# A change to a kernel

A Trainium2 kernel in Tile. Each change is traced through the code before it is run; then its result is given, and at the end why.

## The inputs

From the reference program:

~~~python
kernel_name = 'mk_flamingo_gated_d2_seqx_r2_d0c4ad'
~~~

The reference program's inputs, by name, type and shape:

~~~text
x: float32 [4, 1024, 1024]
ctx_2048: float32 [4, 1024, 1024]
g_xattn: float32 [2]
g_ffn: float32 [2]
L0_ffn_weight: float32 [1024, 1024]
L0_ffn_norm_weight: float32 [1024]
L1_ffn_router_w: float32 [1024, 8]
L1_ffn_Wa: float32 [8, 1024, 128]
L1_ffn_Wb: float32 [8, 128, 1024]
~~~

## The kernel

This version passes the check below. Parts that the changes do not touch are left out, as marked.

~~~python
import math
from contextlib import ExitStack
import concourse.bass as bass
import concourse.tile as tile
from concourse import bass_isa, mybir
from concourse.ap import dram_disjoint_views
from concourse.masks import make_identity, make_upper_triangular
from concourse._compat import with_exitstack
F32 = mybir.dt.float32
BF16 = mybir.dt.bfloat16
I32 = mybir.dt.int32
U32 = mybir.dt.uint32
AF = mybir.ActivationFunctionType
ALU = mybir.AluOpType
AX = mybir.AxisListType
RED = bass_isa.ReduceOp
PSUM = bass.MemoryType.PSUM
DRAM = bass.MemoryType.DRAM
P = 128
D = 1024
NB = D // P
HALF = 512
NE = 8
TOP_K = 2
NC = 2 * NE
# ... lines 26 to 28 left out
W_COL, K_COL, B_COL, XW = D, D + 2, D + 3, D + 4
# ... lines 30 to 32 left out
W_EPS = 1e-6
# ... lines 34 to 56 left out
):
    nc = tc.nc
    B, S, _ = x.shape
    NT = B * S // P
    TPB = S // P
    xr = x.rearrange("b (t p) d -> (b t) p d", p=P)
    mr = media.rearrange("b (t p) d -> (b t) p d", p=P)
    vr = values.rearrange("(t p) d -> t p d", p=P)
    const = ctx.enter_context(tc.tile_pool(name="const", bufs=1))
    small = ctx.enter_context(tc.tile_pool(name="small", bufs=3))
    dram = ctx.enter_context(tc.tile_pool(name="dram", bufs=1, space=DRAM))
    ident = const.tile([P, P], F32, name="ident")
    make_identity(nc, ident)
# ... lines 70 to 73 left out
    half_c = const.tile([P, 1], F32, name="half_c")
    nc.gpsimd.memset(half_c, 0.5)
    halves_c = const.tile([P, NB], F32, name="halves_c")
# ... lines 77 to 85 left out
    wb_sb = const.tile([P, NE, D], F32, name="wb_sb")
    gamma_sb = wb_sb[:, NE // 2, :]
    nc.sync.dma_start(gamma_sb, gamma.partition_broadcast(P))
    mean_all = const.tile([P, NT], F32, name="mean_all")
    a_all = const.tile([P, NT], F32, name="a_all")
    amax_all = const.tile([P, NT], F32, name="amax_all")
    flat16 = wb_sb.rearrange("p e d -> p (e d)").bitcast(BF16)
    w0T = flat16[:, 0 : NB * D].rearrange("p (k d) -> p k d", k=NB)
    q16, qT16 = (flat16[:, i * D : (i + 1) * D] for i in (12, 13))
    w_scale = const.tile([P, 1], F32, name="w_scale")
    NTOK = NT * P
# ... lines 97 to 101 left out
    EARLY = 12
    assert EARLY <= ((NT - LATE) * P - (NE - 1) * (P - 1)) // P
# ... lines 104 to 107 left out
    x1_dram = [dram.tile([P, D], F32, name=f"x1_{t}", tag=f"x1_{t}") for t in range(NT)]
    def power(dst, src, exponent):
        nc.gpsimd.tensor_tensor(dst, src, exponent, ALU.pow)
# ... lines 111 to 123 left out
    def normalize(dst, src, mv, rstd, name, scale=1.0):
        if scale != 1.0:
            k = small.tile([P, 1], F32, tag="lnk", name=f"lnk_{name}")
            nc.vector.tensor_scalar(k, rstd, scale, None, ALU.mult)
        else:
            k = rstd
        nb = small.tile([P, 1], F32, tag="lnb", name=f"lnb_{name}")
        nc.vector.tensor_scalar(nb, mv[:, 0:1], k, -1.0, ALU.mult, ALU.mult)
        nc.scalar.activation(dst, src, AF.Identity, bias=nb, scale=k)
    def cols(k):
        return slice(k * P, (k + 1) * P)
    with ExitStack() as s1:
        w1 = s1.enter_context(tc.tile_pool(name="w1", bufs=2))
        wqp = s1.enter_context(tc.tile_pool(name="wqp", bufs=4))
        ps_t = s1.enter_context(tc.tile_pool(name="ps_t", bufs=2, space=PSUM))
# ... lines 139 to 146 stand in the diff
            return wb_sb[:, 7, :]
        class Fp8:
            def tiny(self, name):
                return small.tile(
                    [P, NB], F32, tag=f"{name}{self.name[0]}", name=f"{name}_{self.name}"
# ... lines 152 to 164 stand in the diff
                            FP8_FLOOR, ALU.mult, ALU.max,
                        )
                    for k in range(NB):
                        nc.vector.scalar_tensor_tensor(
                            y[:, cols(k)], src[:, cols(k)], up[:, k : k + 1],
                            k16[:, cols(k)], ALU.mult, ALU.add,
                        )
                self.q = w1.tile([P, D], BF16, tag=f"q{name[0]}", name=f"q8_{name}")
# ... lines 173 to 179 stand in the diff
                            self.y[:, cols(k)], src[:, cols(k)], AF.Copy, scale=scale[:, k : k + 1]
                        )
                    else:
                        nc.scalar.activation(
                            self.y[:, cols(k)], src[:, cols(k)], AF.Identity,
                            bias=bias[:, k : k + 1], scale=scale[:, k : k + 1],
# ... lines 186 to 203 stand in the diff
                nc.vector.tensor_reduce(
# ... lines 205 to 215 stand in the diff
                if not self.scaled:
                    self.lift = self.tiny("lift")
                    nc.vector.tensor_scalar(self.lift, self.up, FP8_LIFT, None, ALU.mult)
                self.down = self.tiny("down")
                nc.gpsimd.tensor_scalar(self.down, safe, 1.0 / FP8_MAX, None, ALU.mult)
            def magnitude(self):
                self.size = w1.tile([P, D], BF16, tag="sizew", name=f"size_{self.name}")
                nc.scalar.activation(self.size, self.c, AF.Abs)
            def scale(self):
                self.spread_out(self.c, self.up)
            def round(self):
                if self.scaled:
                    self.add(self.size, self.y)
                else:
# ... lines 230 to 238 stand in the diff
            def load(self):
                self.x = w1.tile([P, D], F32, tag="x", name=f"x_{self.t}", bufs=6)
                nc.sync.dma_start(self.x, xr[self.t])
            def sum(self):
                self.tot = small.tile([P, 1], F32, tag="tota", name=f"tot_a{self.t}")
                nc.scalar.activation(junk(), self.x, AF.Copy, accum_out=self.tot)
            def mean(self):
                self.mu = small.tile([P, 1], F32, tag="mua", name=f"mu_a{self.t}")
# ... lines 247 to 253 stand in the diff
            def variance(self):
                ve = small.tile([P, 1], F32, tag="vea", name=f"ve_a{self.t}")
                nc.vector.tensor_scalar(ve, self.tot2, 1.0 / D, LN_EPS, ALU.mult, ALU.add)
                self.rstd = small.tile([P, 1], F32, tag="rstda", name=f"rstd_a{self.t}")
                power(self.rstd, ve, neg_half)
            def range(self):
                sqmax = self.tiny("sqmax")
                nc.vector.tensor_reduce(
                    sqmax, self.sq.rearrange("p (b k) -> p b k", k=P), AX.X, ALU.max
                )
                self.amax = self.tiny("amax")
                power(self.amax, sqmax, halves_c)
                nc.gpsimd.tensor_scalar(
                    self.amax, self.amax, self.rstd, ACT_EPS, ALU.mult, ALU.max
                )
            def scales(self):
                inv = self.tiny("inv")
                nc.vector.reciprocal(inv, self.amax)
                self.up, self.off, self.down = (self.tiny(n) for n in ("up", "off", "down"))
                nc.gpsimd.tensor_scalar(self.up, inv, FP8_MAX, self.rstd, ALU.mult, ALU.mult)
                nc.gpsimd.tensor_scalar(self.off, self.up, self.mu, -1.0, ALU.mult, ALU.mult)
                nc.gpsimd.tensor_scalar(self.down, self.amax, 1.0 / FP8_MAX, None, ALU.mult)
            def scale(self):
                self.spread_out(self.x, self.up, self.off)
            def round(self):
                self.add(self.size, self.y)
            def restore(self):
                self.hd = w1.tile([P, NB, P], F32, tag="hd", name=f"hd_{self.t}")
                self.dequantize(self.hd)
            def transpose(self):
                self.pt = []
                for g in range(2):
                    pt = ps_t.tile([P, 4, P], F32, tag="pt", name=f"ptx_{self.t}_{g}")
                    for j in range(4):
                        nc.tensor.transpose(pt[:, j, :], self.hd[:, 4 * g + j, :], ident)
                    self.pt.append(pt)
            def take(self):
                self.hT = w1.tile([P, NB, P], F32, tag="hT", name=f"hT_{self.t}")
                for g in range(2):
                    nc.scalar.copy(self.hT[:, 4 * g : 4 * g + 4, :], self.pt[g])
            def product(self, hf):
                if hf == 0:
                    self.pm = ps_m.tile([P, D], F32, tag="mm", name=f"mm_{self.t}")
                wq = wqs[self.t // TPB, hf]
                for k in range(NB):
                    nc.tensor.matmul(
                        self.pm[:, hf * HALF : (hf + 1) * HALF], self.hT[:, k, :], wq[:, k, :],
                        start=(k == 0), stop=(k == NB - 1),
                    )
            def residual(self):
                t = self.t
                self.x1 = w1.tile([P, D], F32, tag="x1", name=f"x1s_{t}")
                tot = small.tile([P, 1], F32, tag="totr", name=f"tot_r{t}")
                nc.vector.scalar_tensor_tensor(
                    self.x1, self.pm, tg_x0, self.x, ALU.mult, ALU.add, accum_out=tot
                )
# ... lines 310 to 318 stand in the diff
                )
            def factor(self):
                t = self.t
                va = small.tile([P, 1], F32, tag="va", name=f"va_{t}")
                nc.vector.tensor_scalar(
                    va, self.tot3, (1.0 + RMS_EPS) / D, RMS_EPS * LN_EPS, ALU.mult, ALU.add
                )
                power(a_all[:, t : t + 1], va, neg_half)
            def extreme(self):
                t, a = self.t, a_all[:, self.t : self.t + 1]
                um = small.tile([P, 1], F32, tag="um", name=f"um_{t}")
                nc.vector.tensor_tensor_reduce(
                    wb_sb[:, 5, :], self.sq1, gamma_2, 1.0, 0.0, ALU.mult, ALU.max, um
# ... lines 332 to 339 stand in the diff
        def load_linear(hf):
            w = wqp.tile([P, NH, D], F32, tag="wq", name=f"w0_{hf}")
            nc.sync.dma_start(
                w, w_t[hf * HALF : (hf + 1) * HALF, :].rearrange("(j p) o -> p j o", p=P)
            )
            raw.extend(w[:, j, :] for j in range(NH))
        def ternary_sum(j):
            nc.scalar.activation(junk(), raw[j], AF.Abs, accum_out=part[:, j : j + 1])
        def ternary_scale():
            tot = small.tile([P, 1], F32, tag="wtot", name="wtot", bufs=1)
            nc.vector.tensor_reduce(tot, part, AX.X, ALU.add)
            tot_all = small.tile([P, 1], F32, tag="wtota", name="wtota", bufs=1)
            nc.gpsimd.partition_all_reduce(tot_all, tot, P, RED.add)
            nc.vector.tensor_scalar(
                w_scale, tot_all, 1.0 / (D * D), SCALE_EPS, ALU.mult, ALU.max
            )
            nc.vector.reciprocal(w_inv, w_scale)
        def ternary_block(j):
            w = raw[j]
            nc.vector.tensor_scalar(w, w, w_inv, 1.0, ALU.mult, ALU.min)
            nc.vector.tensor_scalar(w, w, -1.0, MAGIC, ALU.max, ALU.add)
            nc.scalar.activation(w0T[:, j, :], w, AF.Identity, bias=neg_magic)
        rows = [Rows(t) for t in range(NT)]
# ... lines 363 to 481 stand in the diff
            rows[NT - 1].extreme()
    rowmax = small.tile([P, 1], F32, tag="rowmax", name="rowmax", bufs=1)
    nc.vector.tensor_reduce(rowmax, amax_all, AX.X, ALU.max)
    power(rowmax, rowmax, half_c)
    a_scale = const.tile([P, 1], F32, name="a_scale")
    nc.gpsimd.partition_all_reduce(a_scale, rowmax, P, RED.max)
    nc.vector.tensor_scalar(a_scale, a_scale, SCALE_EPS, None, ALU.max)
    to_q = const.tile([P, 1], F32, name="to_q")
    nc.vector.reciprocal(to_q, a_scale)
    nc.vector.tensor_scalar(to_q, to_q, QP, None, ALU.mult)
    aq_all = const.tile([P, NT], F32, name="aq_all")
    nc.vector.tensor_scalar(aq_all, a_all, to_q, None, ALU.mult)
    f0_scale = const.tile([P, 1], F32, name="f0_scale")
    nc.vector.tensor_scalar(f0_scale, a_scale, 1.0 / QP, w_scale, ALU.mult, ALU.mult)
    nc.vector.tensor_tensor(f0_scale, f0_scale, tg_f0, ALU.mult)
    before = const.tile([P, P], BF16, name="before")
    make_upper_triangular(nc, before, float(APART), diag=False)
# ... lines 499 to 505 left out
    token = const.tile([P, NT], I32, name="token")
    nc.gpsimd.iota(token, pattern=[[P, NT]], base=0, channel_multiplier=1)
    seen = const.tile([P, NC], BF16, name="seen")
    nc.gpsimd.memset(seen, 0.0)
    wts = ctx.enter_context(tc.tile_pool(name="wts", bufs=1))
    wa_sb = wts.tile([P, NE, NB, P], F32, name="wa_sb")
    wr_sb = wts.tile([P, NB, NE], F32, name="wr_sb")
    eT_x = wts.tile([P, 2 * 4, XW], F32, name="eT_x")
    eT_all = [
        eT_x[:, 4 * i : 4 * i + 4, :].rearrange("p i m -> p (i m)")[:, 0 : 4 * D].rearrange(
            "p (i k j) -> p i k j", i=4, k=NB
# ... lines 517 to 519 left out
    w2 = ctx.enter_context(tc.tile_pool(name="w2", bufs=2))
    ps_s = ctx.enter_context(tc.tile_pool(name="ps_s", bufs=2, space=PSUM))
    ps_t = ctx.enter_context(tc.tile_pool(name="ps_t2", bufs=1, space=PSUM))
    ps_v = ctx.enter_context(tc.tile_pool(name="ps_v", bufs=2, space=PSUM))
    ps_a = ctx.enter_context(tc.tile_pool(name="ps_a", bufs=1, space=PSUM))
# ... lines 525 to 529 left out
    zero = w2.tile([P, XW], F32, tag="x", name="zero", bufs=6)
# ... lines 531 to 535 left out
    def late(t):
        return int(t >= NT - LATE)
    xs, kvs, qs, vTs = {}, {}, {}, {}
    def load_rows(t):
        xs[t] = w2.tile([P, XW], F32, tag="x", name=f"y_{t}", bufs=6)
        nc.sync.dma_start(xs[t][:, 0:D], x1_dram[t])
    def load_keys(t):
        kvs[t] = w2.tile([P, D], F32, tag="kv", name=f"kv_{t}")
        nc.sync.dma_start(kvs[t], mr[t])
    def load_values(t):
        vTs[t] = w2.tile([P, NB, P], F32, tag="vT", name=f"vT_{t}")
# ... lines 547 to 551 left out
    def halves(hf):
        return slice(hf * HALF, (hf + 1) * HALF)
    class BitLinear:
        def __init__(self, t):
            self.t, self.x = t, xs[t][:, 0:D]
        def scale(self):
            t = self.t
            self.u = wb_sb[:, 5, :]
            nc.vector.scalar_tensor_tensor(
                self.u, self.x, mean_all[:, t : t + 1], gamma_sb, ALU.subtract, ALU.mult
            )
# ... lines 563 to 571 left out
        def transpose(self):
            self.pt = ps_t.tile([P, NB, P], BF16, tag="pt", name=f"ptq_{self.t}")
            for k in range(NB):
                nc.tensor.transpose(self.pt[:, k, :], self.q[:, k * P : (k + 1) * P], ident16)
            self.qT = qT16.rearrange("p (k j) -> p k j", k=NB)
            nc.scalar.copy(self.qT, self.pt)
        def product(self, hf):
            cols = halves(hf)
            po = ps_a.tile([P, HALF], F32, tag="acc", name=f"f0_{self.t}_{hf}")
            for k in range(NB):
                nc.tensor.matmul(
                    po, self.qT[:, k, :], w0T[:, k, cols],
                    start=(k == 0), stop=(k == NB - 1),
                )
            self.po = po
        def add(self, hf):
            cols = halves(hf)
            nc.vector.scalar_tensor_tensor(
                self.x[:, cols], self.po, f0_scale, self.x[:, cols], ALU.mult, ALU.add
# ... lines 591 to 600 left out
        def queries(self):
            t = self.t
            qs[t] = w2.tile([P, D], F32, tag="q", name=f"q_{t}")
            nc.scalar.activation(qs[t], self.x, AF.Identity, bias=self.nb, scale=self.k)
    class Softmax:
        def __init__(self, t, mb):
            self.t, self.mb, self.name = t, mb, f"{t}_{mb}"
        def scores(self):
# ... lines 609 to 616 left out
            nc.vector.tensor_reduce(nmax, sc, AX.X, ALU.max, negate=True)
            self.rden = small.tile([P, 1], F32, tag="rden", name=f"rden_{self.name}")
            self.e = w2.tile([P, D], F32, tag="e", name=f"e_{self.name}", bufs=3)
# ... lines 620 to 623 left out
        def weights(self):
            nc.scalar.activation(self.e, self.e, AF.Copy, scale=self.rden)
        def turn(self):
            t, hf, j = self.t, self.mb // 4, self.mb % 4
            if j == 0:
                sq = w2.tile([P, 4, XW], F32, tag="sq", name=f"sq_{t}_{hf}")
                sqs[t] = sq.rearrange("p i m -> p (i m)")[:, 0 : 4 * D].rearrange(
                    "p (q k j b) -> p q k j b", q=4, k=NB, j=4
                )
            sq = sqs[t]
            nc.vector.transpose(
                sq[:, :, :, j, :], self.e.rearrange("p (k q a) -> p q k a", k=NB, q=4)
            )
            if j == 3:
                eT = eT_all[hf]
                for i in range(4):
                    for q in range(4):
                        nc.sync.dma_start(
                            eT[32 * q : 32 * q + 32, i, :, :],
                            sq[32 * i : 32 * i + 32, q, :, :, :].rearrange(
# ... lines 644 to 646 left out
                eTs[t, hf] = eT
        def cross(self):
            t, j = self.t, self.mb % 4
            if j == 0:
                eT = w2.tile([P, 4, XW], F32, tag="sq", name=f"eT_{t}")
                eTs[t, 1] = eT.rearrange("p i m -> p (i m)")[:, 0 : 4 * D].rearrange(
                    "p (k m) -> p k m", k=NB
                )
            eT = eTs[t, 1].rearrange("p k (j m) -> p k j m", j=4)
            pts = [
                pool.tile([P, 4, P], F32, tag=tag, name=f"pt_e_{self.name}_{tag}")
                for pool, tag in ((ps_t, "pt"), (ps_a, "acc"))
            ]
            for g, pt in enumerate(pts):
                for i in range(4):
                    k = 4 * g + i
                    nc.tensor.transpose(pt[:, i, :], self.e[:, k * P : (k + 1) * P], ident)
            nc.scalar.copy(eT[:, 0:4, j, :], pts[0])
            nc.vector.tensor_copy(eT[:, 4:8, j, :], pts[1])
    def crossed(t, mb):
        return t == NT - 1 and mb >= 4
    sqs, eTs, avs = {}, {}, {}
    def attend(t, hf, piece):
        if piece == 0:
            avs[t] = ps_v.tile([P, HALF], F32, tag="av", name=f"av_{t}_{hf}")
        eT, po = eTs[t, hf], avs[t]
        for k in (2 * piece, 2 * piece + 1):
            if crossed(t, 4 * hf):
# ... lines 675 to 678 left out
            nc.tensor.matmul(
                out_ap, vTs[t][:, k, :], weights, start=(k == 0), stop=(k == NB - 1)
            )
    def attended(t, hf):
        cols, x = halves(hf), xs[t]
        nc.vector.scalar_tensor_tensor(
            x[:, cols], avs[t], tg_x1, x[:, cols], ALU.mult, ALU.add
        )
    class Route:
        def __init__(self, t):
            self.t, self.x = t, xs[t]
        def moments(self):
# ... lines 691 to 700 left out
            power(self.nrm, self.nrm, half_c)
# ... lines 702 to 704 left out
        def normalize(self):
# ... lines 706 to 708 left out
            self.h = w2.tile([P, D], F32, tag="h", name=f"hm_{t}", bufs=1)
            nc.scalar.activation(
                self.h, self.x[:, 0:D], AF.Identity, bias=nb, scale=self.rstd
            )
        def transpose(self, g):
            if g == 0:
                self.hT = w2.tile([P, NB, P], F32, tag="mT", name=f"hmT_{self.t}", bufs=1)
            self.pt = ps_t.tile([P, 4, P], F32, tag="pt", name=f"pt_hmT_{self.t}_{g}")
            for j in range(4):
                k = 4 * g + j
                nc.tensor.transpose(
                    self.pt[:, j, :], self.h[:, k * P : (k + 1) * P], ident
                )
        def take(self, g):
            nc.scalar.copy(self.hT[:, 4 * g : 4 * g + 4, :], self.pt)
        def logits(self):
            self.pr = ps_a.tile([P, NE], F32, tag="acc", name=f"pr_{self.t}")
            for k in range(NB):
                nc.tensor.matmul(
                    self.pr, self.hT[:, k, :], wr_sb[:, k, :],
                    start=(k == 0), stop=(k == NB - 1),
                )
        def softmax(self):
# ... lines 732 to 736 left out
            nc.vector.tensor_reduce(lmax, lg, AX.X, ALU.max, negate=True)
# ... lines 738 to 740 left out
        def choose(self):
# ... lines 742 to 744 left out
            top = small.tile([P, 8], F32, tag="top", name=f"top_{t}")
            nc.vector.max(top, pe)
            idx = small.tile([P, 8], U32, tag="idx", name=f"idx_{t}")
            nc.vector.max_index(idx, top, pe)
# ... lines 749 to 751 left out
            nc.vector.tensor_tensor(wsum, top[:, 0:1], top[:, 1:2], ALU.add)
            nc.vector.reciprocal(wsum, wsum)
            rw = small.tile([P, 3], F32, tag="rw", name=f"rw_{t}")
            nc.vector.tensor_scalar(rw[:, 0:2], top[:, 0:2], wsum, tg_f1, ALU.mult, ALU.mult)
            nc.vector.tensor_scalar(rw[:, 2:3], top[:, 0:1], wsum, tg_f1, ALU.mult, ALU.mult)
# ... lines 757 to 778 left out
        def count(self):
            self.pk = ps_t.tile([P, NC], F32, tag="pt", name=f"pk_{self.t}")
            nc.tensor.matmul(self.pk, steps16, seen, start=True, stop=False)
            nc.tensor.matmul(self.pk, before, self.oh, start=False, stop=True)
        def enlist(self):
            t = self.t
            ahead = small.tile([P, NC], F32, tag="ahead", name=f"ahead_{t}")
            nc.vector.tensor_tensor(ahead, self.pk, self.oh, ALU.mult)
            nc.vector.tensor_tensor(seen, seen, self.oh, ALU.add)
            rank = small.tile([P, TOP_K], F32, tag="rank", name=f"rank_{t}")
            nc.vector.tensor_reduce(
                rank, ahead.rearrange("p (i e) -> p i e", i=TOP_K), AX.X, ALU.add
            )
            self.slot = small.tile([P, TOP_K], I32, tag="slot", name=f"slot_{t}")
# ... lines 793 to 804 left out
    def step(t, mb, before):
        now = Softmax(t, mb) if 0 <= t < NT else None
        lin, lin2 = lins.get(t + 1), lins.get(t + 2)
        done = t - 1 if 0 < t <= NT else None
# ... lines 809 to 825 left out
        elif mb == 1:
            if lin:
                lin.product(1)
# ... lines 829 to 832 left out
            if lin2:
                lin2.scale()
        elif mb == 2:
# ... lines 836 to 841 left out
        elif mb == 3:
# ... lines 843 to 847 left out
        elif mb == 4:
# ... lines 849 to 852 left out
        elif mb == 5:
# ... lines 854 to 858 left out
        elif mb == 6:
            if route:
                route.choose()
        elif mb == 7:
# ... lines 863 to 872 left out
        elif mb == 5 and lin2:
            lin2.transpose()
        elif mb == 6 and lin2:
            lin2.product(0)
        if before and crossed(before.t, before.mb):
            before.cross()
        if mb == 0 and 0 <= t < NT:
            load_values(t)
        if mb == 2 and t + 3 < NT:
            load_rows(t + 3)
            lins[t + 3] = BitLinear(t + 3)
        if mb == 3 and 0 <= t + 1 < NT:
# ... lines 885 to 887 left out
        elif mb == 4 and 0 < t <= NE:
            load_expert(t - 1)
        return now
    plans = ctx.enter_context(tc.tile_pool(name="plans", bufs=1))
# ... lines 892 to 907 left out
    class Plan:
# ... lines 909 to 912 left out
        def tile(self, name, rows, cols=1, dtype=F32):
            tag = f"{name}_{self.name}" if name in ("idx", "experts", "taken") else name
            return plans.tile([rows, cols], dtype, tag=tag, name=f"{name}_{self.name}")
        def measure(self):
# ... lines 917 to 922 left out
            nc.vector.tensor_scalar(u, u, MAGIC, MAGIC, ALU.add, ALU.subtract)
            if e:
                nc.vector.tensor_tensor(u[0 : e.nc, :], u[0 : e.nc, :], e.taken, ALU.subtract)
# ... lines 926 to 928 left out
        def place(self):
# ... lines 930 to 936 left out
            nc.vector.tensor_tensor(starts, ends, self.units, ALU.subtract)
            self.vals = self.tile("vals", n, 2)
            nc.vector.memset(self.vals[:, 1:2], 1.0)
            nc.vector.tensor_scalar(
                self.vals[:, 0:1], row_f[0:n, :], float(LIST), starts, ALU.mult, ALU.subtract
# ... lines 942 to 946 left out
            self.of = self.tile("of", n, self.n)
# ... lines 948 to 951 left out
            if not e:
# ... lines 953 to 955 left out
                nc.vector.tensor_scalar(
                    self.taken, ends, float(self.n), first, ALU.min, ALU.subtract
                )
        def find(self):
# ... lines 960 to 966 left out
            nc.vector.tensor_scalar(rest, row_f[0:m, :], float(NROW), None, ALU.subtract)
# ... lines 968 to 970 left out
            rows = self.tile("rows", m, dtype=I32)
            nc.vector.tensor_scalar(rows, rows_f, float(NROW), None, ALU.add)
            self.lists = w2.tile([P, P * APART], I32, tag="h", name=f"lists_{self.name}", bufs=1)
            src = list_dram if self.earlier else lists[0]
            nc.gpsimd.indirect_dma_start(
                self.lists[0:m, :], None, src[:, :], bass.IndirectOffsetOnAxis(ap=rows[:, :1], axis=0)
            )
        def list(self):
            m = self.n
            lists_f = w2.tile([P, P], F32, tag="mT", name=f"lists_f_{self.name}", bufs=1)
# ... lines 981 to 984 left out
            pl = ps_t.tile([P, m], F32, tag="pt", name=f"pl_{self.name}")
            nc.tensor.transpose(pl, lists_f, ident[0:m, 0:m])
# ... lines 987 to 992 left out
    class Unit:
# ... lines 994 to 998 left out
        def gather(self):
# ... lines 1000 to 1002 left out
            elif j < 10:
# ... lines 1004 to 1006 left out
            if place is None:
                place = w2.tile([P, XW], F32, tag="x", name=f"xg_{s}", bufs=6)
            self.x, self.to = place, place[:, 0:D]
            src = x3_parts[0][0 : (NT - LATE) * P] if self.plan is early else x3_dram
# ... lines 1011 to 1024 left out
        def normalize(self):
            self.h = w2.tile([P, D], F32, tag="kv", name=f"hg_{self.s}")
            nc.scalar.activation(
                self.h, self.x[:, 0:D], AF.Identity,
                bias=self.x[:, B_COL : B_COL + 1], scale=self.x[:, K_COL : K_COL + 1],
            )
        def transpose(self):
            s = self.s
            self.hT = w2.tile([P, NB, P], F32, tag="q", name=f"hgT_{s}")
            if self.plan is early:
                pt = ps_s.tile([P, NB, P], F32, tag="sc", name=f"pt_hg_{s}")
                pts = [pt[:, 0:4, :], pt[:, 4:8, :]]
            else:
                pts = [
                    pool.tile([P, 4, P], F32, tag=tag, name=f"pt_hg_{s}_{tag}")
                    for pool, tag in ((ps_t, "pt"), (ps_a, "acc"))
                ]
            for k in range(NB):
                nc.tensor.transpose(
                    pts[k // 4][:, k % 4, :], self.h[:, k * P : (k + 1) * P], ident
                )
            for g, pt in enumerate(pts):
                nc.scalar.copy(self.hT[:, 4 * g : 4 * g + 4, :], pt)
        def choose(self):
# ... lines 1049 to 1052 left out
            self.wa = arena["w"][:, self.s % 2, 0:D].rearrange("p (k r) -> p k r", k=NB)
# ... lines 1054 to 1058 left out
        def fetch(self):
            nc.vector.tensor_copy(
                self.wb, wb_sb[:, bass.ds(self.e, 1), :].rearrange("p o d -> p (o d)")
            )
        def down(self):
            s = self.s
            po = ps_v.tile([P, P], F32, tag="av", name=f"dn_{s}")
            for k in range(NB):
                nc.tensor.matmul(
                    po, self.wa[:, k, :], self.hT[:, k, :],
                    start=(k == 0), stop=(k == NB - 1),
# ... lines 1070 to 1072 left out
        def up(self):
            po = ps_s.tile([P, D], F32, tag="sc", name=f"up_{self.s}")
            for hf in range(2):
                nc.tensor.matmul(
                    po[:, halves(hf)], self.yT, self.wb[:, halves(hf)], start=True, stop=True
                )
            self.po = po
        def finish(self):
            s, i = self.s, self.i
            o = w2.tile([P, D], F32, tag="e", name=f"og_{s}", bufs=3)
# ... lines 1083 to 1091 left out
    def tail(before):
        t = NT - 1
        listed, last = routes[t - 2], routes[t - 1]
        before.cross()
        for name in ("w", "x"):
            arena[name] = w2.tile([P, 4, XW], F32, tag="sq", name=f"arena_{name}")
# ... lines 1098 to 1101 left out
        last.moments()
# ... lines 1103 to 1107 left out
        last.normalize()
# ... lines 1109 to 1111 left out
        last.transpose(0)
        last.take(0)
        attend(t, 0, 3)
        last.transpose(1)
        last.take(1)
        attended(t, 0)
        attend(t, 1, 0)
        last.logits()
# ... lines 1120 to 1122 left out
        last.softmax()
# ... lines 1124 to 1127 left out
        last.choose()
        us[6].gather()
        attend(t, 1, 3)
        last.classify()
# ... lines 1132 to 1135 left out
        last.count()
        last.enlist()
        last.send()
        us[1].transpose()
        us[0].down()
        routes[t].normalize()
        us[2].normalize()
    def hooks(s):
        h = [nothing] * 4
        r = routes[NT - 1]
        if s == 0:
            h[3] = lambda: (r.transpose(0), r.take(0))
        elif s == 1:
            h[1] = lambda: (r.transpose(1), r.take(1))
            h[3] = r.logits
        elif s == 2:
# ... lines 1152 to 1154 left out
        elif s == 3:
            h[1] = lambda: (r.count(), r.enlist(), r.send())
            h[2] = rest.measure
        elif s == 4:
            h[1] = rest.place
            h[3] = rest.find
        elif s == 6:
# ... lines 1162 to 1166 left out
    with tc.manual_schedule(engines=ORDERED):
        for t in range(-2, NT):
            for mb in range(NB):
                if t == NT - 1 and mb == 4:
                    early.find()
                now = step(t, mb, now)
                e = (t - NT + 2) * NB + mb - 3
                if 0 <= e < NE:
                    nc.sync.dma_start(wb_sb[:, e, :], wb[e])
                if t == NT - 1:
                    if mb == 2:
                        early.measure()
                    elif mb == 3:
                        early.place()
                    elif mb == 6:
# ... lines 1182 to 1186 left out
        for s, u in enumerate(us):
            begin, first, second, end = hooks(s)
            begin()
            ahead = min(s + 7, EARLY) if s < 7 else min(s + 14, done + 2)
            for a in us[done:ahead]:
                a.gather()
            done = max(done, min(ahead, NU))
# ... lines 1194 to 1197 left out
            if s + 1 < NU:
                us[s + 1].down()
# ... lines 1200 to 1216 left out
def kernel(**inputs):
# ... lines 1218 to 1223 left out
    m = _np.asarray(inputs["ctx_2048"]).reshape(-1, P, NB, P)
# ... lines 1225 to 1243 left out
~~~

## The check

Each version is built for the chip and then run in the instruction-level simulator with its race detector on. The run must end, and the outputs must be finite and agree with the reference within bounds. A version can fail by a data race, a semaphore race, a deadlock, NaN or inf, wrong values, a read of memory that it has not written, or a refusal by the build. The simulator fills memory that was never written with NaN and refuses most reads of bytes that still belong to an earlier tile. Tile gives a tile its slot at its first write; tiles of one tag take their slots in the order in which the code first writes them, while other ready work may be reordered; a deadlock over slots is found when the kernel is built.

## Change 1, to the kernel above

~~~diff
--- before.py
+++ after.py
@@ -139,8 +139,8 @@
         ps_m = s1.enter_context(tc.tile_pool(name="ps_m", bufs=3, space=PSUM))
         gamma_2 = wb_sb[:, 6, :]
         nc.scalar.activation(gamma_2, gamma_sb, AF.Square)
-        warm = small.tile([P, 1], F32, tag="warm", name="warm", bufs=1)
-        nc.gpsimd.partition_all_reduce(warm, half_c, P, RED.max)
+        ones_8 = w1.tile([NB, P], F32, tag="ones_8", name="ones_8", bufs=1)
+        nc.gpsimd.memset(ones_8, 1.0)
         wqs = {}
         NH = HALF // P
         def junk():
@@ -152,13 +152,13 @@
                 )
             def add(self, sizes, src, up=None):
                 name = self.name
-                k16 = w1.tile([P, D], BF16, tag="k16", name=f"k16_{name}")
+                k16 = w1.tile([P, D], BF16, tag="k16", name=f"k16_{name}", bufs=1)
                 if up is None:
                     nc.vector.tensor_scalar(k16, sizes, FP8_LIFT, FP8_FLOOR, ALU.mult, ALU.max)
                     y = src
                     nc.vector.tensor_tensor(y, src, k16, ALU.add)
                 else:
-                    y = w1.tile([P, D], F32, tag="y", name=f"y8_{name}")
+                    y = w1.tile([P, D], F32, tag="yw", name=f"y8_{name}")
                     for k in range(NB):
                         nc.vector.tensor_scalar(
                             k16[:, cols(k)], sizes[:, cols(k)], self.lift[:, k : k + 1],
@@ -173,7 +173,7 @@
                 nc.vector.tensor_tensor(self.q, y, k16, ALU.subtract)
             def spread_out(self, src, scale, bias=None):
                 name = self.name
-                self.y = w1.tile([P, D], F32, tag="y", name=f"y8_{name}")
+                self.y = w1.tile([P, D], F32, tag=f"y{name[0]}", name=f"y8_{name}", bufs=1 + (name[0] == "w"))
                 for k in range(NB):
                     if bias is None:
                         nc.scalar.activation(
@@ -186,18 +186,23 @@
                         )
                 self.size = w1.tile([P, D], BF16, tag=f"size{name[0]}", name=f"size_{name}")
                 nc.scalar.activation(self.size, self.y, AF.Abs)
-            def dequantize(self, dst):
+            def dequantize(self, dst, shared=0):
                 for k in range(NB):
-                    nc.scalar.activation(
-                        dst[:, k, :], self.q[:, cols(k)], AF.Copy,
-                        scale=self.down[:, k : k + 1],
-                    )
+                    down = self.down[:, k : k + 1]
+                    if k < NB - shared:
+                        nc.scalar.activation(
+                            dst[:, k, :], self.q[:, cols(k)], AF.Copy, scale=down
+                        )
+                    else:
+                        nc.vector.tensor_scalar(
+                            dst[:, k, :], self.q[:, cols(k)], down, None, ALU.mult
+                        )
         class Media(Fp8):
             def __init__(self, t):
                 self.t, self.name = t, f"w{t}"
                 self.scaled = t < TPB and t % 2 == 0
             def load(self):
-                self.c = w1.tile([P, D], F32, tag="c", name=f"c_{self.t}", bufs=3)
+                self.c = w1.tile([P, D], F32, tag="c", name=f"c_{self.t}", bufs=4)
                 nc.sync.dma_start(self.c, vr[self.t])
             def range(self):
                 rmax = self.tiny("rmax")
@@ -205,11 +210,26 @@
                     rmax, self.c.rearrange("p (b k) -> p b k", k=P), AX.X, ALU.max,
                     apply_absolute_value=True,
                 )
-                self.amax = self.tiny("bmax")
-                nc.gpsimd.partition_all_reduce(self.amax, rmax, P, RED.max)
-            def scales(self):
+                if self.t > TPB:
+                    self.amax = self.tiny("bmax")
+                    nc.gpsimd.partition_all_reduce(self.amax, rmax, P, RED.max)
+                    return
+                turned = ps_t.tile([NB, P], F32, tag="pt", name=f"rmaxT_{self.t}")
+                nc.tensor.transpose(turned, rmax, ident)
+                top = small.tile([NB, 1], F32, tag="topw", name=f"top_{self.name}")
+                nc.vector.tensor_reduce(top, turned, AX.X, ALU.max)
+                spot = small.tile([NB, NB], F32, tag="spot", name=f"spot_{self.name}")
+                nc.vector.tensor_scalar(spot, ident[0:NB, 0:NB], top, None, ALU.mult)
+                self.amax = ps_t.tile([P, NB], F32, tag="pt", name=f"bmax_{self.t}")
+                nc.tensor.matmul(self.amax, ones_8, spot, start=True, stop=True)
                 safe = self.tiny("safe")
                 nc.vector.tensor_scalar(safe, self.amax, W_EPS, None, ALU.max)
+                self.safe = safe
+            def scales(self):
+                if self.t > TPB:
+                    self.safe = self.tiny("safe")
+                    nc.vector.tensor_scalar(self.safe, self.amax, W_EPS, None, ALU.max)
+                safe = self.safe
                 self.up = self.tiny("up")
                 nc.vector.reciprocal(self.up, safe)
                 nc.vector.tensor_scalar(self.up, self.up, FP8_MAX, None, ALU.mult)
@@ -230,9 +250,9 @@
                     self.add(self.size, self.c, self.up)
             def store(self):
                 b, hf, j = self.t // TPB, self.t % TPB // NH, self.t % NH
-                if j == 0:
+                if (b, hf) not in wqs:
                     wqs[b, hf] = wqp.tile([P, NB, HALF], F32, tag="wq", name=f"wq_{b}_{hf}")
-                self.dequantize(wqs[b, hf][:, :, cols(j)])
+                self.dequantize(wqs[b, hf][:, :, cols(j)], 4 if b else 1)
         class Rows(Fp8):
             def __init__(self, t):
                 self.t, self.name = t, f"x{t}"
@@ -247,7 +267,7 @@
                 nc.vector.tensor_scalar(self.mu, self.tot, 1.0 / D, None, ALU.mult)
             def square(self):
                 self.tot2 = small.tile([P, 1], F32, tag="totb", name=f"tot_b{self.t}")
-                self.sq = w1.tile([P, D], F32, tag="sqa", name=f"sq_a{self.t}")
+                self.sq = w1.tile([P, D], F32, tag="sqa", name=f"sq_a{self.t}", bufs=1)
                 nc.scalar.activation(
                     self.sq, self.x, AF.Square, bias=self.mu, scale=-1.0, accum_out=self.tot2
                 )
@@ -310,9 +330,9 @@
                 nc.sync.dma_start(x1_dram[t], self.x1)
                 self.mean1 = mean_all[:, t : t + 1]
                 nc.vector.tensor_scalar(self.mean1, tot, 1.0 / D, None, ALU.mult)
-            def spread(self, again=False):
-                self.tot3 = small.tile([P, 1], F32, tag="totc", name=f"tot_c{self.t}{again}")
-                self.sq1 = w1.tile([P, D], F32, tag="sqc", name=f"sq_c{self.t}{again}", bufs=1)
+            def spread(self):
+                self.tot3 = small.tile([P, 1], F32, tag="totc", name=f"tot_c{self.t}")
+                self.sq1 = w1.tile([P, D], F32, tag="sqc", name=f"sq_c{self.t}", bufs=1)
                 nc.scalar.activation(
                     self.sq1, self.x1, AF.Square, bias=self.mean1, scale=-1.0,
                     accum_out=self.tot3,
@@ -332,8 +352,17 @@
                 )
                 nc.vector.tensor_scalar(amax_all[:, t : t + 1], um, a, a, ALU.mult, ALU.mult)
             def reload(self):
-                self.x1 = w1.tile([P, D], F32, tag="c", name=f"x1r_{self.t}", bufs=3)
+                self.x1 = w1.tile([P, D], F32, tag="c", name=f"x1r_{self.t}", bufs=4)
                 nc.sync.dma_start(self.x1, x1_dram[self.t])
+            def late_extreme(self):
+                t, u = self.t, wb_sb[:, 5, :]
+                um = small.tile([P, 1], F32, tag="um", name=f"um_{t}")
+                nc.vector.scalar_tensor_tensor(
+                    u, self.x1, self.mean1, gamma_sb, ALU.subtract, ALU.mult
+                )
+                nc.vector.tensor_reduce(um, u, AX.X, ALU.max, apply_absolute_value=True)
+                nc.vector.tensor_scalar(um, um, a_all[:, t : t + 1], None, ALU.mult)
+                nc.vector.tensor_tensor(amax_all[:, t : t + 1], um, um, ALU.mult)
         raw = []
         part = small.tile([P, NB], F32, tag="wpart", name="wpart", bufs=1)
         w_inv = small.tile([P, 1], F32, tag="winv", name="w_inv", bufs=1)
@@ -363,119 +392,135 @@
         media_t = [Media(t) for t in range(NT)]
         def at(items, t):
             return items[t] if 0 <= t < len(items) else None
+        waiting = [r for r in rows[: NT - TPB] if r.t % 3]
         def step(t):
-            near, new, ahead, past = (at(rows, t + i) for i in (1, 2, 3, -1))
-            m, mp, mn = (at(media_t, t + TPB + i) for i in (0, -1, 2))
+            near, new, ahead, far, past, old = (at(rows, t + i) for i in (1, 2, 3, 4, -1, -2))
+            mp, m, mr, mn = (at(media_t, t + TPB + i) for i in (-1, 0, 1, 3))
             last = t - (NT - TPB)
-            rows[t].product(0)
+            if ahead:
+                ahead.mean()
+            if new:
+                new.scales()
+            if t:
+                rows[t].product(0)
+            if near:
+                near.restore()
+            if mp and t:
+                mp.store()
+            if ahead:
+                ahead.square()
             if past:
                 past.residual()
-            if near:
-                near.restore()
-            if m:
-                m.range()
-                m.magnitude()
-            if mp and t:
-                mp.store()
-            if m:
-                m.scales()
+            if mr:
+                mr.range()
             if new:
                 new.scale()
-            if m:
-                m.round()
-            if new:
-                new.round()
-            if ahead:
-                ahead.sum()
             if near:
                 near.transpose()
                 near.take()
-            rows[t].product(1)
-            if ahead:
-                ahead.mean()
-                ahead.square()
-            if past:
-                past.spread()
-                past.factor()
-                if last > 0:
-                    past.extreme()
+            if m:
+                m.scales()
+                m.round()
+            if old:
+                old.factor()
+                if old not in waiting:
+                    old.extreme()
             if ahead:
                 ahead.variance()
                 ahead.range()
-                ahead.scales()
-            again = [r for r in rows[: NT - TPB] if last >= 0 and r.t // 3 == last]
-            for r in again:
-                r.spread(True)
-                r.extreme()
-            if at(rows, t + 4):
-                rows[t + 4].load()
+            if new:
+                new.round()
+            rows[t].product(1)
+            if past:
+                past.spread()
+            if mr:
+                mr.magnitude()
+            if far:
+                far.sum()
+            if at(rows, t + 5):
+                rows[t + 5].load()
             if mn:
                 mn.load()
-            for r in rows[: NT - TPB]:
-                if r.t // 3 == last + 1:
+            if last >= 0:
+                for r in waiting[2 * last : 2 * last + 2]:
+                    r.late_extreme()
+            if last >= -1:
+                for r in waiting[2 * last + 2 : 2 * last + 4]:
                     r.reload()
             if last in (0, 1):
                 load_linear(last)
             if 1 <= last < 5:
                 ternary_sum(2 * last - 2)
                 ternary_sum(2 * last - 1)
-            if last == 5:
+            if last == 4:
                 ternary_scale()
             if 5 <= last:
                 for j in range(3 * (last - 5), min(3 * (last - 4), NB)):
                     ternary_block(j)
-        def stats(r):
-            r.sum()
-            r.mean()
-            r.square()
-            r.variance()
-            r.range()
-            r.scales()
         with tc.manual_schedule(engines=ORDERED):
             media_t[0].load()
             rows[0].load()
-            media_t[1].load()
-            media_t[2].load()
-            for r in rows[1:4]:
+            for i in (1, 2, 3):
+                media_t[i].load()
+            for r in rows[1:5]:
                 r.load()
+            media_t[0].range()
+            rows[0].sum()
+            rows[0].mean()
+            rows[0].square()
+            media_t[1].range()
             for i in range(TPB // 2):
                 m, n = media_t[2 * i : 2 * i + 2]
-                m.range()
-                if i == 0:
-                    rows[0].sum()
-                    rows[0].mean()
-                    rows[0].square()
-                n.range()
+                if i == 2:
+                    rows[1].scales()
                 n.magnitude()
                 m.scales()
                 n.scales()
                 m.scale()
-                n.round()
                 if i == 0:
                     rows[0].variance()
                     rows[0].range()
                     rows[0].scales()
-                m.round()
-                for j in (2 * i + 3, 2 * i + 4):
-                    media_t[j].load()
-                m.store()
-                if i == 0:
                     rows[0].scale()
                 elif i == 1:
-                    stats(rows[1])
+                    rows[1].sum()
+                elif i == 2:
+                    rows[1].scale()
+                else:
+                    rows[2].sum()
+                n.round()
+                if i in (1, 3):
+                    rows[(i + 1) // 2].mean()
+                    rows[(i + 1) // 2].square()
+                for j in (2 * i + 2, 2 * i + 3):
+                    if j <= TPB:
+                        media_t[j].range()
+                m.round()
+                for j in (2 * i + 4, 2 * i + 5):
+                    if j < TPB + 3:
+                        media_t[j].load()
                 n.store()
+                m.store()
                 if i == 0:
                     rows[0].round()
                     rows[0].restore()
                     rows[0].transpose()
                     rows[0].take()
+                elif i == 1:
+                    rows[1].variance()
+                    rows[1].range()
+                    rows[0].product(0)
                 elif i == 2:
-                    rows[1].scale()
                     rows[1].round()
-                    stats(rows[2])
-            media_t[TPB + 1].load()
+                else:
+                    rows[2].variance()
+                    rows[2].range()
+                    rows[3].sum()
+                    media_t[TPB].magnitude()
             for t in range(NT):
                 step(t)
+            rows[NT - 2].factor()
+            rows[NT - 2].extreme()
             rows[NT - 1].residual()
             rows[NT - 1].spread()
             rows[NT - 1].factor()
~~~

### Trace

1. The hunks, in order.
- Setup: the `warm` all-reduce goes; `ones_8` [8,128] F32 comes in `w1`, bufs=1.
- `add`: `k16` drops to 1 buffer; the unscaled `y` uses tag `yw`.
- `spread_out`: tags `yw` (2) and `yx` (1).
- `dequantize`: the last `shared` blocks move to Vector.
- Media: tag `c` goes from 3 to 4. For t <= TPB, `range` uses PE through two `pt` PSUM tiles and makes `safe`; `scales` branches.
- `store`: tile creation keyed by `not in wqs`, shared 4 or 1.
- Rows: `sqa` has 1 buffer, `spread` loses `again`, `late_extreme` is new, `reload` uses bufs=4.
- `step`, prologue and epilogue are reordered, with loads one stage earlier.

2. Constants. `NH` = 4 and `hf = t % TPB // NH` over two halves give TPB = 8. `ternary_block` runs for last = 5, 6, 7 over NB = 8; x is [4, 1024, 1024], so NT = 32 and `last = t - 24`.

3. Is the new maximum legal and right? `rmax` is [128,8]. `transpose(turned, rmax, ident)` gives [8,128] F32 in PSUM, one bank. `top` [8,1] is the free-axis max. `spot` is `ident[0:8,0:8]` times `top`, a diagonal [8,8]. `matmul(self.amax, ones_8, spot)` computes ones_8.T @ spot, so [128,8], every partition holding top[k] in column k. K = 8, all operands start at partition 0, lhsT and rhs sit in SBUF, the output in PSUM. `start=True` sets first_mm, so old bits do not matter (the Trainium skill, PSUM). Vector reads PSUM with one tensor input each time, which is allowed. `ones_8` is filled by `nc.gpsimd.memset(ones_8, 1.0)` in SBUF before the first use. Each product is 1.0 times a value plus zeros, so the result is the max itself.

4. PSUM slots. `ps_m` has 3 tiles of 4 KiB, 6 banks; `ps_t` has 2 banks; 8 in all, unchanged. Can `pt` block? In `range`, `turned` is last read by the `top` reduce, and `amax` by `tensor_scalar(safe, self.amax, ...)` in the same call. Each `transpose` of a row is followed by `take`. No `pt` tile is held across another call that needs both slots. Closed.

5. Which media get which stage? Ranges in the prologue: 0, 1, then j = 2i+2, 2i+3 up to 8, hence 0..8, all PE form. Step t ranges mr = t+9, GpSimd form. `scales` for t > 8 builds `safe`; for 8 it uses `self.safe`. Magnitudes: n = 1, 3, 5, 7, then `media_t[TPB].magnitude()`, then mr. Rounds: m = t+8. Stores: mp = t+7 from t = 1. Media 7 is already stored in the prologue. No gap.

6. Media loads on tag `c`, 4 slots. Preloaded 0..3. i=0 loads 4, 5 after `m.scale` of 0 and `n.round` of 1; i=1 loads 6, 7; i=2 loads 8, 9; i=3 loads 10 only (11 fails `j < TPB + 3`). Step 0 loads 11 into the slot of 7, already rounded. Step 4 loads 15. After the last media load, 31 at step 20, the reloads follow: `waiting` = the 16 rows below 24 with `t % 3` not 0 (1, 2, 4, 5, 7, 8, and so on). At t=23 rows 1, 2 take slots of media 28, 29, rounded at t=20, 21. At t=24 rows 4, 5 take those of 30, 31, rounded at t=22, 23. At t=25 rows 7, 8 take the slots of rows 1, 2, read by `late_extreme` at t=24. No circular wait.

7. `yw` and `k16`. In the prologue `m.scale()` writes one `yw`, `n.round()` the second, `m.round()` reads the first; the next pair follows both releases. Two live, two slots. `k16` is written and last read inside one `add`, so one slot suffices. Both `yw` calls ask for 2 (default 2, and 1 + True). `yx`: row 0 scale and round within i=0, row 1 within i=2, and in a step `new.scale` then `new.round`. `sizew` carries n and m, two slots; `qw` likewise, both stored before the next pair.

8. Small tags of 3. `safew`: at most two live before their `scales`. `downw`: step t stores media t+7 before scales of t+8. `mua`: t+3 is written while t+2 is still read by `off`. `totc`: written at step t, read by `factor` at t+1. `amaxx`: written by range, read by scales a step later. None needs a fourth.

9. Row pipeline. Row 0 finishes `take` in i=0. Row 1: sum, mean, square, variance, range in i=1; scales, scale, round in i=2; restore at step 0 as `near`. Row 2: sum to range in i=3; scales, scale, round at step 0. Row 3: sum in i=3; mean, square, variance, range at step 0. Row 4: `far.sum()` at step 0. At a middle step 6: scales of 8, mean of 9, sum of 10. Step 29 rounds nothing past row 31 because `new` = row 31 and `ahead` is None. `sqa` at one slot: square and range share a step.

10. Row loads, 6 slots: rows 0..4 first, then t+5. Step 1 loads row 6 into row 0's slot after `past.residual()`. Step 0 loads row 5 into a fresh slot.

11. Weights. Is `wqs[0,0]` complete at `rows[0].product(0)`? It is issued in i=1 after stores of 1, 0, 3, 2, and the odd-first order is covered by `if (b, hf) not in wqs`. `if t:` avoids repeating it. Step 0's product(1) follows stores 4..7. At t=8, product(0) needs media 8..11, stored at t=1..4; product(1) needs 12..15, the last stored at t=8 before it. `load_linear(0)` at t=24 takes the slot of `wqs[2,0]`, last read at t=23. Closed.

12. Extremes. `old` rows 0, 3, 6 and so on to 21, and 24..29, run in steps; 30 and 31 in the epilogue; the 16 rows of `waiting` in `late_extreme`. `sqc` has one slot: `old.extreme()` of t-2 precedes `past.spread()` of t-1, and row 30's extreme precedes row 31's spread. Row 7: factor at t=9, late at t=26. Its value is (max|(x1-mean)*gamma| * a)^2, equal to max((mean-x1)^2*gamma^2)*a*a. Scratch `wb_sb[:, 5, :]` overlaps neither w0T (slices 0 to 3), gamma (4), gamma_2 (6) nor junk (7).

13. Ternary. At last=4 sums 6 and 7 precede `ternary_scale()`; blocks begin at last=5. Vector dequantization reads bf16 and writes F32 SBUF with a [P,1] scalar, legal.

14. Space. `w1` after the change in KiB: k16 2, yw 8, yx 4, q 8, size 8, c 16, x 24, sqa 4, hd 8, hT 8, x1 8, sqc 4, ones_8 0.5, sum 102.5. With `wqp` 64 it is 166.5; net growth is 2.5. `wb_sb` adds 32, giving 198.5 against about 208. The visible second phase holds wts about 64.4 and w2 about 100 plus `plans`, with the same const and small pools below it. So the remaining const and small need to stay under about 9.5 KiB; the printed ones are mostly [P,1], [P,8], [P,16], [P,32] and a few [P,P] tiles. The full total cannot be formed because const lines are left out.

15. Weighing. Nothing found is a fault. The riskiest new access is the PE broadcast of the block maximum through the two shared `pt` banks; `tensor_scalar(safe, self.amax, W_EPS, ...)`, in the same call, releases it. What remains is the unseen part of the space sum. The forecast is a pass.

Verdict before the run: it passes the check (chance of passing: 87 in 100).

### Result

The version passed the check.

## Why change 1 passed

A near version deadlocked:

~~~text
DeadlockException: Deadlock detected!
Tile y8_w1_249 (needed by I-258, InstTensorScalarPtr from kernel.py::168) is waiting for a slot of tag 'y' of pool 'w1' (bufs=2); all of that tag's slots are held by y8_w0_209, y8_x0_237.
Tile c_5_299 (needed by I-300, InstDMACopy from kernel.py::206) is waiting for a slot of tag 'c' of pool 'w1' (bufs=4); all of that tag's slots are held by c_1_150, c_2_152, c_3_154, c_4_297.
Tile x_6_921 (needed by I-922, InstDMACopy from kernel.py::261) is waiting for a slot of tag 'x' of pool 'w1' (bufs=6); all of that tag's slots are held by x_0_148, x_1_156, x_2_158, x_3_160, x_4_162, x_5_786.
[cut]
~~~

From that version to this one:

~~~diff
--- before.py
+++ after.py
@@ -153,5 +153,5 @@
             def add(self, sizes, src, up=None):
                 name = self.name
-                k16 = w1.tile([P, D], BF16, tag="k16", name=f"k16_{name}")
+                k16 = w1.tile([P, D], BF16, tag="k16", name=f"k16_{name}", bufs=1)
                 if up is None:
                     nc.vector.tensor_scalar(k16, sizes, FP8_LIFT, FP8_FLOOR, ALU.mult, ALU.max)
@@ -159,5 +159,5 @@
                     nc.vector.tensor_tensor(y, src, k16, ALU.add)
                 else:
-                    y = w1.tile([P, D], F32, tag="y", name=f"y8_{name}")
+                    y = w1.tile([P, D], F32, tag="yw", name=f"y8_{name}")
                     for k in range(NB):
                         nc.vector.tensor_scalar(
@@ -174,5 +174,5 @@
             def spread_out(self, src, scale, bias=None):
                 name = self.name
-                self.y = w1.tile([P, D], F32, tag="y", name=f"y8_{name}")
+                self.y = w1.tile([P, D], F32, tag=f"y{name[0]}", name=f"y8_{name}", bufs=1 + (name[0] == "w"))
                 for k in range(NB):
                     if bias is None:
~~~

The tightest place is i = 0 of the prologue. `m.scale()` first writes `y8_w0`, `rows[0].scale()` then writes `y8_x0`, and only after that does `n.round()` need a tile for `y8_w1`. `m.round()`, which last reads `y8_w0`, and `rows[0].round()`, which last reads `y8_x0`, both come later in code order and use Vector, as `n.round()` does.

In the near version all three tiles share tag `y` with two slots. Its message shows exactly this: `y8_w1_249` waits while `y8_w0_209` and `y8_x0_237` hold the slots. The instruction that waits stands ahead of the ones that would free a slot.

The passing version uses `tag="yw"` in `add` and `tag=f"y{name[0]}"` in `spread_out`. Media tiles then have two slots, enough for w0 and w1, and the row tile has its own `yx` slot. The waits of `c_5_299` and `x_6_921` are likely consequences: `c_1` is still needed by the stalled `n.round()`. The cut to one `k16` buffer does not resolve this cycle; each `k16` is last read inside its own `add`.

The deciding rule, from the stated check and the message, is that a tile takes a slot at its first write and waits while every slot of its tag is held. The deadlocked version yields no program for a chip.

The trace in hindsight. Step 7 decided the case: it counted "Two live, two slots" for `yw` and placed row 0's `yx` scale and round within i = 0. It did not say that `rows[0].scale()` falls between `m.scale()` and `n.round()`, which is why a shared two-slot tag fails, and step 15 ranked the PSUM broadcast of the block maximum as the riskiest access instead. The recounts hold: 102.5 KiB for `w1`, growth of 2.5 KiB, and 198.5 KiB with `wqp` and `wb_sb`. Step 14 rested on left-out const lines; the pass settles that the build found space and that no slot cycle remains.

To carry over. When a change moves a row's tile write between two stages of a media pair, list the tiles of each shared tag that are live at the next first write, and check that the instruction waiting for a slot does not stand ahead of the readers that would free it.
